# A change to a kernel

A Trainium2 kernel in raw Bass. Each change is traced through the code before it is run; then its result is given, and at the end why.

## The inputs

The reference program's inputs, by name, type and shape:

~~~text
x: float32 [6250, 128]
src: int32 [106250]
dst: int32 [106250]
edge_attr_3: float32 [106250, 3]
edge_attr_64: float32 [106250, 64]
edge_weight: float32 [106250]
L0_gnn_virt_h: float32 [1, 128]
L0_gnn_virt_edge_index: int32 [2, 1]
L0_gnn_Wq: float32 [128, 128]
L0_gnn_bq: float32 [128]
L0_gnn_Wk: float32 [128, 128]
L0_gnn_bk: float32 [128]
L0_gnn_Wv: float32 [128, 128]
L0_gnn_bv: float32 [128]
L1_gnn_W1n: float32 [128, 128]
L1_gnn_b1n: float32 [128]
L1_gnn_W2n: float32 [128, 128]
L1_gnn_b2n: float32 [128]
L1_gnn_W1e: float32 [64, 128]
L1_gnn_b1e: float32 [128]
L1_gnn_W2e: float32 [128, 128]
L1_gnn_b2e: float32 [128]
L1_gnn_gin_eps: float32 []
L1_gnn_rms_w: float32 [128]
L2_gnn_W_up0: float32 [32, 32]
L2_gnn_W_up1: float32 [32, 32]
L2_gnn_mlp_w0: float32 [8, 64]
L2_gnn_mlp_b0: float32 [64]
L2_gnn_mlp_w1: float32 [64, 64]
L2_gnn_mlp_b1: float32 [64]
L2_gnn_mlp_w2: float32 [64, 128]
L2_gnn_mlp_b2: float32 [128]
L2_gnn_W_out0: float32 [64, 32]
L2_gnn_W_out1: float32 [64, 32]
L3_gnn_W_src: float32 [128, 128]
L3_gnn_b_src: float32 [128]
L3_gnn_W_dst: float32 [128, 128]
L3_gnn_b_dst: float32 [128]
L3_gnn_W_v: float32 [128, 128]
L3_gnn_b_v: float32 [128]
~~~

## The kernel

This version passes the check below. Parts that the changes do not touch are left out, as marked.

~~~python
from contextlib import ExitStack
import concourse.bass as bass
from concourse import mybir
P = 128
N_NODES = 6250
N_EDGES = 106250
D = 128
BLOCK = 4
STREAMS = 4
X_TILES = 12
N_TILES = -(-N_NODES // P)
N_CHUNKS = -(-N_EDGES // P)
GROUP = 4
ROUND = 10
SPAN = 5
N_GROUPS = -(-(N_CHUNKS + N_TILES - 1) // (GROUP * ROUND)) * ROUND
N_ITEMS = GROUP * N_GROUPS
ITEM_TILES = -(-N_ITEMS // P)
ITEMS_PAD = ITEM_TILES * P
N_BLOCKS = -(-N_TILES // BLOCK)
LONG_ROUND, MSG_ROUND = 20, 16
LEAD0, LEAD2 = 7, 6
CHUNK_GROUPS = -(-N_CHUNKS // GROUP)
BEHIND = (N_TILES - 1 + GROUP - 1) // GROUP
# ... lines 25 to 28 left out
MUL, NB, RH = 32, 8, 64
SQ3 = 3.0 ** 0.5
AVG = 16.0
FAR = 1 << 20
STEP = 2.0 ** 106
# ... lines 34 to 37 left out
I32 = mybir.dt.int32
BF16 = mybir.dt.bfloat16
ALU = mybir.AluOpType
ACT = mybir.ActivationFunctionType
AX = mybir.AxisListType
DVE_ENGINE = mybir.EngineType.DVE
PE_ENGINE = mybir.EngineType.PE
# ... lines 45 to 50 stand in the diff
W2 = 256
W3 = 256
SIDE = 256
ACC_W = 3 * D
class Counter:
    def __init__(self, sem, by=1, base=0):
        self.sem, self.by, self.base, self.at, self.per, self.round = sem, by, base, 0, 0, 0
    def did(self, instruction):
        instruction.then_inc(self.sem, self.by)
        self.at += self.by
        return self, self.at
def wait(engine, *marks):
    last = {}
    for counter, at in marks:
        last[counter] = max(at, last.get(counter, 0))
    for counter, at in last.items():
        engine.wait_ge(counter.sem, counter.round * counter.per + (counter.base + at))
class Phase(ExitStack):
    def __init__(self, nc, tag, earlier):
        super().__init__()
        self.nc, self.tag, self.sems, self.earlier = nc, tag, [], earlier
    def sb(self, name, shape, dt=F32):
        return self.enter_context(self.nc.sbuf_tensor(f"{self.tag}_{name}", shape, dt))
    def sem(self, name):
        self.sems.append(self.nc.alloc_semaphore(f"{self.tag}_{name}"))
        return self.sems[-1]
    def end(self):
        self.earlier.extend(self.sems)
# ... lines 79 to 108 left out
def build(nc, a):
    PE, V, A, G, SP = nc.tensor, nc.vector, nc.scalar, nc.gpsimd, nc.sync
    ENGINES = (PE, V, A, G, SP)
    earlier, cleared = [], Counter(nc.alloc_semaphore("cleared"))
# ... lines 113 to 115 left out
    item_rows = dram("item_rows", [3, ITEMS_PAD], I32)
# ... lines 117 to 121 left out
    kv_t = dram("kv_t", [N_TILES * P, 2 * D])
    x1_t = dram("x1_t", [N_TILES * P, D + 1])
    up_t = dram("up_t", [N_TILES * P, D])
    fsv_t = dram("fsv_t", [N_TILES * P, 2 * D])
    def by_tile(table):
        return table.rearrange("(t p) d -> p t d", p=P)
    def carry(engine, sem):
        engine.sem_inc(sem, 1)
    def sb(ctx, name, shape, dt=F32):
        return ctx.enter_context(nc.sbuf_tensor(name, shape, dt))
    x = sb(root, "x", [P, N_TILES, D])
    acc = sb(root, "acc", [P, N_TILES, ACC_W])
    local = sb(root, "local", [P, ITEMS_PAD])
    src = sb(root, "src", [P, ITEMS_PAD + SPAN * GROUP], I32)
    inv_root_deg = sb(root, "inv_root_deg", [P, N_TILES])
    w_sdv, b_sdv = (sb(root, n, [P, 3 * D]) for n in ("w_sdv", "b_sdv"))
    src_c = sb(root, "src_c", [P, ITEM_TILES * P], I32)
    of_nodes = sb(root, "of_nodes", [P, 7, D])
    w2e, w1n, w2n, w_up, b2e, b2n, rms_w = (of_nodes[:, n, :] for n in range(7))
    w_out = sb(root, "w_out", [P, 2, D])
    b1n, eps1 = sb(root, "b1n", [P, 1]), sb(root, "eps1", [P, 1])
    ident = sb(root, "ident", [P, P])
    node_iota = sb(root, "node_iota", [P, P])
    ones_col = sb(root, "ones_col", [P, 1])
    tile_of = sb(root, "tile_of", [1, ITEMS_PAD], I32)
    node_step = sb(root, "node_step", [P, 1])
    banks = root.enter_context(nc.psum_tensor("banks", [P, 8, 512], F32))
    bank = [banks[:, i, :] for i in range(8)]
    def side(tiles):
        return acc[:, tiles, SIDE:SIDE + D]
    def vec_row(v):
        return v.rearrange("(a n) -> a n", a=1).to_broadcast([P, v.shape[0]])
    def vec_col(v):
        return v.rearrange("(n a) -> n a", a=1)
    def counters(ctx):
        return lambda name, by=1: Counter(ctx.sem(name), by)
    def tables(ctx, closing, loaded_x, loaded_qkv, made_ident, cleared_x, first_weights):
        w_qkv, b_qkv = first_weights
        make = counters(ctx)
        pe, v, act, g = make("pe"), make("v"), make("act"), make("g")
        dma = lambda name: make(name, 16)
        d_head, d_out, d_rows, d_tile, d_ints, d_chunks = (
            dma(n) for n in ("d_head", "d_out", "d_rows", "d_tile", "d_ints", "d_chunks"))
        firsts = sb(ctx, "firsts", [P, ITEM_TILES, 2], I32)
        lasts = sb(ctx, "lasts", [P, ITEM_TILES, 1], I32)
        m = v.did(V.memset(firsts[:], 0))
        m = v.did(V.memset(lasts[:], 0))
        wait(SP, m)
        whole = N_CHUNKS // P
        rest = N_CHUNKS - whole * P
        with nc.allow_non_contiguous_dma(reason="a few destinations of each chunk"):
            for to, cols in ((firsts, slice(0, 2)), (lasts, slice(P, P + 1))):
                of = a["int_rows"][:, cols]
# ... lines 175 to 182 stand in the diff
        for n, name in enumerate(("k", "v", "q")):
            A.dma_start(w_qkv[:, n * D:(n + 1) * D], a[f"L0_gnn_W{name}"]).then_inc(loaded_qkv, 16)
            A.dma_start(b_qkv[:, n * D:(n + 1) * D], vec_row(a[f"L0_gnn_b{name}"])).then_inc(loaded_qkv, 16)
        iota_i = sb(ctx, "iota_i", [P, ITEMS_PAD], I32)
        item_i = sb(ctx, "item_i", [P, ITEM_TILES], I32)
        m1 = g.did(G.iota(iota_i[:], pattern=[[1, ITEMS_PAD]], base=0, channel_multiplier=0))
        m2 = g.did(G.iota(item_i[:], pattern=[[P, ITEM_TILES]], base=0, channel_multiplier=1))
        ones, above = sb(ctx, "ones", [P, P]), sb(ctx, "above", [P, P])
        g.did(G.memset(ident[:], 0.0))
        g.did(G.memset(ones_col[:], 1.0))
        m3 = g.did(G.memset(ones[:], 1.0))
# ... lines 194 to 199 stand in the diff
        iota = sb(ctx, "iota", [P, ITEMS_PAD])
        item_no = sb(ctx, "item_no", [P, ITEM_TILES])
        wait(V, m1, m2)
        m_iota = v.did(V.tensor_copy(iota[:], iota_i[:]))
        m = v.did(V.tensor_copy(item_no[:], item_i[:]))
        v.did(V.tensor_copy(node_iota[:], iota_i[:, 0:P]))
        wait(V, m)
        v.did(V.tensor_scalar(node_step[:], item_no[:, 0:1], STEP, None, ALU.mult))
        yield V, 1.5
        tiles_i = sb(ctx, "tiles_i", [P, 3, ITEM_TILES], I32)
# ... lines 210 to 218 left out
        m = v.did(V.tensor_scalar(upto[:], tiles[:, 2, :], float(N_TILES - 1), 1.0, ALU.min, ALU.add))
        ma = v.did(V.memset(found_by[:, :, 0:1], 1.0))
        mb = v.did(V.scalar_tensor_tensor(out=found_by[:, :, 1:2], in0=tiles[:, 1, :].unsqueeze(2), scalar=-1.0,
                                          in1=tiles[:, 0, :].unsqueeze(2), op0=ALU.add, op1=ALU.subtract))
        mc = v.did(V.tensor_scalar(padding[:], item_no[:], float(N_CHUNKS), float(FAR), ALU.is_ge, ALU.mult))
        wait(V, m)
        m = v.did(V.tensor_tensor(count[:], upto[:], tiles[:, 1, :], ALU.subtract))
# ... lines 226 to 230 left out
        m_upto = v.did(V.tensor_tensor(upto[:], upto[:], count[:], ALU.subtract))
# ... lines 232 to 235 left out
        before = sb(ctx, "before", [P, ITEM_TILES])
# ... lines 237 to 241 left out
        for k in range(ITEM_TILES):
            yield V, 0.6
            m = v.did(V.tensor_scalar(hit[:, k, :], iota[:], before[:, k:k + 1], None, ALU.is_ge))
        yield PE, 6.0
        wait(PE, m, ma, mb)
        for n in range(ITEM_TILES):
            for k in range(ITEM_TILES):
                m = PE.matmul(bank[7][:, 2 * n:2 * n + 2], hit[:, k, n * P:(n + 1) * P], found_by[:, k, :],
                              start=(k == 0), stop=(k == ITEM_TILES - 1))
# ... lines 251 to 259 stand in the diff
        wait(V, m)
# ... lines 261 to 327 stand in the diff
            yield A, 0.7
            wait(A, m)
            copied[n % 2] = act.did(A.activation((local, src)[k][:, lo * P:hi * P], to, ACT.Copy))
        yield A, 1.0
        wait(A, rows_in)
        m = act.did(A.activation(rows_f[:], rows_i[:], ACT.Copy))
        for n, lo in enumerate((0, 4)):
            hi = min(lo + 4, ITEM_TILES)
            to = bank[6 + n][:, 0:(hi - lo) * P]
            yield PE, 1.0
            wait(PE, m, copied[n])
            for q in range(lo, hi):
                mt = PE.transpose(to[:, (q - lo) * P:(q - lo + 1) * P], rows_f[:, q, :], ident[:])
# ... lines 341 to 343 left out
            copied[n] = act.did(A.activation(src_c[:, lo * P:hi * P], to, ACT.Copy))
        yield V, 1.2
        wait(V, m_near)
        m_reset = v.did(V.tensor_tensor(reset[:], near[:, :, 0:P], near[:, :, 1:], ALU.subtract))
        v.did(V.memset(src[:, ITEMS_PAD:], 0))
        yield SP, 0.9
# ... lines 350 to 355 stand in the diff
    class Stream:
        def __init__(self, ctx, number, n_streams):
            self.ctx, self.number = ctx, number
            self.pe, self.v, self.act, self.g = (Counter(ctx.sem(f"{n}{number}")) for n in ("pe", "v", "act", "g"))
            self.out = Counter(ctx.sem(f"out{number}"), 16)
            self.small = self.sb("small", [P, 5, BLOCK])
            self.stats = self.sb("stats", [P, BLOCK, 6])
            self.mean_var = self.sb("mean_var", [P, BLOCK, 2])
            self.n_banks = 2 if n_streams <= STREAMS else 1
            self.bank = [bank[self.n_banks * number + n % self.n_banks] for n in range(2)]
        def sb(self, name, shape, dt=F32):
            return self.ctx.sb(f"{name}{self.number}", shape, dt)
        def start(self, block):
            self.first = block * BLOCK
            self.size = min(BLOCK, N_TILES - self.first)
            self.own = slice(self.first, self.first + self.size)
# ... lines 372 to 374 left out
        def enter(self, engine):
            if engine not in self.entered:
                self.entered.append(engine)
                wait(engine, *self.last_block)
        def rows_are_out(self, engine):
            wait(engine, *self.last_out)
        def flat(self, n):
            return self.bank[n][:, 0:self.size * P]
        def wide(self, n):
            return self.flat(n).rearrange("p (t d) -> p t d", d=P)
        def transpose(self, of, to, n, ready=()):
            yield PE, 0.14 * self.size
            self.enter(PE)
            wait(PE, *ready)
            for j in range(self.size):
                m = PE.transpose(self.bank[n][:, j * P:(j + 1) * P], of(j), ident[:])
            m = self.pe.did(m)
            yield A, 0.6
            self.enter(A)
            wait(A, m)
            return self.act.did(A.activation(sliced(to, self), self.wide(n), ACT.Copy))
        def project(self, pairs, n, ready):
            yield PE, 0.25 * self.size * len(pairs)
            wait(PE, *ready)
# ... lines 399 to 403 left out
        def inverse_root(self, of, factor, eps, ready):
            col, root_of = (self.small[:, n, 0:self.size] for n in (0, 1))
            yield V, 0.15
            wait(V, *ready)
            m = self.v.did(V.tensor_scalar(col, of, factor, eps, ALU.mult, ALU.add))
            yield A, 0.25
            self.enter(A)
# ... lines 411 to 415 left out
        def layernorm(self, z, to, ready):
            yield V, 0.35 * self.size
            wait(V, *ready)
            for j in range(self.size):
                m = self.v.did(V.bn_stats(self.stats[:, j, :], z[:, j, :]))
            wait(V, m)
            for j in range(self.size):
                m = self.v.did(V.bn_aggr(self.mean_var[:, j, :], self.stats[:, j, :]))
            m = yield from self.inverse_root(self.mean_var[:, 0:self.size, 1], 1.0, LN_EPS, [m])
            wait(V, m)
            m = self.v.did(V.scalar_tensor_tensor(out=self.small[:, 4, 0:self.size], in0=self.mean_var[:, 0:self.size, 0],
                                                  scalar=-1.0, in1=self.small[:, 0, 0:self.size], op0=ALU.mult,
                                                  op1=ALU.mult))
            yield A, 0.4 * self.size
            self.rows_are_out(A)
            wait(A, m)
            for j in range(self.size):
                m = self.act.did(A.activation(to(j), z[:, j, :], ACT.Identity, scale=self.small[:, 0, j:j + 1],
                                              bias=self.small[:, 4, j:j + 1]))
            return m
        def project3(self, xt, ready, w, bias, first, rest):
            done = []
            for j in range(self.size):
                ps = self.bank[j % 2]
                yield PE, 0.7
                before = 2 * (j - self.n_banks)
                wait(PE, *(ready if before < 0 else done[before:before + 2]))
                m = self.pe.did(PE.matmul(ps[:, 0:3 * D], xt[:, j, :], w, start=True, stop=True))
                yield V, 0.7
                if j == 0:
                    self.enter(V)
                    self.rows_are_out(V)
                wait(V, m)
# ... lines 449 to 455 stand in the diff
                    k.start(b)
                    yield from steps()
            def age(s):
                return chained[s].first if chained[s] else -1
            streams = [Stream(ctx, s, n_streams) for s in range(n_streams)]
            chained = [None] * bool(also) + streams
            closing = []
            chains = ([also(ctx, closing)] if also else []) + [blocks(k, make(k)) for k in streams]
            upcoming = [next(chain) for chain in chains]
            chain_free, engine_free = [0.0] * bool(also) + [begin] * n_streams, {e: 0.0 for e in ENGINES}
            while any(upcoming):
                at, _, s = min((max(chain_free[s], engine_free[step[0]]), age(s), s)
                               for s, step in enumerate(upcoming) if step)
                engine, weight = upcoming[s]
# ... lines 470 to 475 stand in the diff
            for e in ENGINES:
                wait(e, *closing)
            ctx.end()
    def spread(col, width=D):
# ... lines 480 to 491 stand in the diff
            def steps():
                yield PE, 0.1
                if k.first == 0:
                    PE.wait_ge(made_ident, 1)
                    PE.wait_ge(loaded_qkv, 96)
                for n in range(k.first // X_TILES, (k.first + k.size - 1) // X_TILES + 1):
                    PE.wait_ge(loaded_x[n], 16)
# ... lines 499 to 513 stand in the diff
            zs = k.sb("zs", [P, 2, BLOCK, HEADS0])
            def by_head(t):
                return t.rearrange("p t (h c) -> p t h c", h=HEADS0)
            def steps():
                deg, inv = k.small[:, 2, 0:k.size], inv_root_deg[:, k.own]
                yield V, 0.6
                k.enter(V)
                m = k.v.did(V.tensor_scalar(zs[:, 0, 0:k.size], acc[:, k.own, D:D + HEADS0], 1e-6, None, ALU.add))
                mb = k.v.did(V.tensor_scalar(deg, acc[:, k.own, D + HEADS0], 1.0, None, ALU.max))
                wait(V, m)
                m = k.v.did(V.reciprocal(zs[:, 1, 0:k.size], zs[:, 0, 0:k.size]))
                yield A, 0.25
                k.enter(A)
                wait(A, mb)
                ma = k.act.did(A.activation(k.small[:, 3, 0:k.size], deg, ACT.Sqrt))
                yield V, 0.7
                wait(V, m)
                m = k.v.did(V.tensor_tensor(by_head(sliced(z, k)), by_head(acc[:, k.own, 0:D]),
                                            zs[:, 1, 0:k.size].unsqueeze(3).to_broadcast([P, k.size, HEADS0, HDIM0]),
                                            ALU.mult))
                yield G, 1.4
                k.enter(G)
                wait(G, m)
                m = k.g.did(G.tensor_tensor(sliced(z, k), sliced(z, k), x[:, k.own, :], ALU.add))
                yield V, 0.4
                k.rows_are_out(V)
                wait(V, ma)
                mr = k.v.did(V.reciprocal(inv, k.small[:, 3, 0:k.size]))
                wait(V, mr)
                k.v.did(V.tensor_copy(t1[:, 0:k.size, 0:1], inv.unsqueeze(2)))
                m = yield from k.layernorm(z, lambda j: x[:, k.first + j, :], [m])
                yield G, 1.4
                k.rows_are_out(G)
                wait(G, m)
                m = k.g.did(G.tensor_tensor(t1[:, 0:k.size, 1:], x[:, k.own, :], tiles_of(b2e[:], k.size), ALU.add))
                yield A, 0.4 * k.size
                wait(A, m, mr)
                for j in range(k.size):
                    m = k.act.did(A.activation(t1[:, j, 1:], t1[:, j, 1:], ACT.Copy,
                                               scale=inv_root_deg[:, k.first + j:k.first + j + 1]))
                yield SP, 0.4
                wait(SP, m, (k.v, k.v.at))
                k.out.did(SP.dma_start(by_tile(x1_t)[:, k.own, :], sliced(t1, k)))
            return steps
        node_phase("after0", make, 7)
    def after1():
        def make(k):
            h, ht, z, xb, sq = (k.sb(n, [P, BLOCK, D]) for n in ("h", "ht", "z", "xb", "sq"))
            t2 = k.sb("t2", [P, BLOCK, D])
            def steps():
# ... lines 564 to 569 left out
                ready = yield from k.transpose(lambda j: acc[:, k.first + j, D:W1], ht, 0)
# ... lines 571 to 580 left out
                ready = yield from k.transpose(lambda j: h[:, j, :], ht, 0, [m])
                yield PE, 1.0
                wait(PE, ready)
# ... lines 584 to 587 left out
                m = k.act.did(A.activation(sliced(h, k).rearrange("p t d -> p (t d)"), k.flat(1), ACT.Relu,
                                           bias=b1n[:]))
# ... lines 590 to 609 left out
                ready = yield from k.transpose(lambda j: x[:, k.first + j, :], ht, 1, [m])
# ... lines 611 to 620 left out
    def after2():
        def make(k):
            ht, ht2, z = (k.sb(n, [P, BLOCK, D]) for n in ("ht", "ht2", "z"))
            t3 = k.sb("t3", [P, BLOCK, 2 * D])
            def steps():
# ... lines 626 to 637 left out
                ready = yield from k.transpose(lambda j: x[:, k.first + j, :], ht, 1, [m])
                done = yield from k.project3(ht, [ready], w_sdv[:], b_sdv, lambda j: t3[:, j, :],
                                             lambda j: side(k.first + j))
                yield SP, 0.4
                wait(SP, *done)
# ... lines 643 to 645 left out
    def after3():
# ... lines 647 to 649 left out
        def inverses(ctx, closing):
            make = counters(ctx)
# ... lines 652 to 657 left out
            ready = [act.did(A.activation(side(own), acc[:, own, 0:D], ACT.Ln, bias=tiny[:])) for own in blocks]
# ... lines 659 to 663 left out
        def make(k):
# ... lines 665 to 700 left out
    class EdgePass:
        def __init__(self, ctx, table, width, sums, slots=ROUND, fixed=(), sels=SPAN, own=0, turns=2, cleared=False,
                     source=src, half=SPAN, groups=N_GROUPS, reuse=ROUND, sel=None,
                     rows=None):
            self.ctx, self.sb, self.sem, self.table, self.sums = ctx, ctx.sb, ctx.sem, table, sums
# ... lines 706 to 717 left out
            self.s_rows = [self.sem(f"rows{u}") for u in range(slots)]
# ... lines 719 to 724 left out
            for to, of in fixed:
                SP.dma_start(to, of).then_inc(self.s_load, 16)
            self.loads = 16 * len(fixed)
            self.cleared = cleared
            if not cleared:
                V.memset(acc[:, :, 0:sums], 0.0).then_inc(self.zeroed, 1)
            if fixed:
                for e in (PE, V, A):
                    e.wait_ge(self.s_load, self.loads)
# ... lines 734 to 744 left out
        def gather(self, g, s_free, s_ahead=None, lead=0):
# ... lines 746 to 758 left out
            for i in range(GROUP):
                at = (g.u % self.per_round) * GROUP + i
                index = self.index[:, at:at + 1] if from_ring else self.source[:, g.n * GROUP + i:g.n * GROUP + i + 1]
                G.indirect_dma_start(out=self.rows[:, u, i, 0:self.width], out_offset=None, in_=self.table,
                                     in_offset=bass.IndirectOffsetOnAxis(ap=index, axis=0)
# ... lines 764 to 768 left out
        def have_rows(self, engine, g):
            engine.wait_ge(self.s_rows[g.at(self.slots)], (g.turn(self.slots) + 1) * 64)
# ... lines 771 to 779 left out
        def selector(self, in_place=False):
            away = None if in_place else self.sb("away", [P, GROUP, P])
            s_away = self.sem("away")
            def distance(g):
# ... lines 784 to 788 left out
                to = self.place_of_sel(g) if in_place else away
                for i in range(GROUP):
                    m = A.activation(to[:, i, :], node_iota[:], ACT.Abs,
                                     bias=local[:, ds(g.n * GROUP + i, 1)], scale=-1.0)
# ... lines 793 to 814 left out
        def add(self, i, s_scaled=None):
            def stage(g):
# ... lines 817 to 827 left out
                elif not self.cleared:
                    V.wait_ge(self.zeroed, 1)
                to = acc[:, ds(self.tiles_to[i], 1), 0:self.sums]
                V.tensor_tensor(to, to, bank[n_bank][:, col:col + self.sums].unsqueeze(1), ALU.add
                                ).then_inc(self.s_added[i], 1)
            return stage
        def tiles(self, g, engine):
            _, tiles = nc.values_load_multi_w_load_instructions(
                tile_of[0:1, ds(g.n * GROUP, GROUP)], engines=(engine,), min_val=0, max_val=N_TILES - 1,
                skip_runtime_bounds_check_because=CLIPPED)
            return tiles
        def run(self, stages, stored=()):
            pipeline(nc, stages, self.per_round, self.rounds)
            self.ctx.clear_earlier()
            cleared.did(G.drain())
            for e in ENGINES:
# ... lines 844 to 846 left out
                e.wait_ge(cleared.sem, cleared.at)
                e.wait_ge(self.s_added[GROUP - 1], N_GROUPS)
                carry(e, self.s_carry)
            self.ctx.end()
    def quad(b, width=P):
        return bank[b][:, 0:GROUP * width].rearrange("p (i d) -> p i d", i=GROUP)
    def of_chunks(stage):
# ... lines 854 to 860 stand in the diff
            clip = ps.sb("clip", [P, 2, GROUP * HEADS0])
            msg = ps.sb("msg", [P, SPAN, GROUP, W0])
            s_q, s_prod, s_dots, s_clip, s_score, s_msg, ones = (
                ps.sem(n) for n in ("q", "prod", "dots", "clip", "score", "msg", "ones"))
            near = ps.sb("near", [P, SPAN, GROUP, P + 1])
            apart, sel_t = ps.sb("apart", [P, GROUP, P]), ps.sb("sel_t", [P, 2, GROUP, P])
            minus_node = ps.sb("minus_node", [P, 1])
            s_near, s_kept = [ps.sem(f"near{u}") for u in range(SPAN)], [ps.sem(f"kept{u}") for u in range(2)]
            s_t, s_apart, ready = (ps.sem(n) for n in ("t", "apart", "ready"))
            distance, at_zero = ps.selector()
            V.tensor_scalar(minus_node[:], node_step[:], -1.0 / STEP, None, ALU.mult).then_inc(ready, 1)
            A.wait_ge(ready, 1)
            V.memset(msg[:, :, :, W0 - 1], 1.0).then_inc(ones, 1)
            PE.wait_ge(ones, 1)
            def gather(g):
# ... lines 876 to 878 left out
                SP.dma_start(near[:, g.at(SPAN)].rearrange("p i e -> p (i e)"),
                             near_d[ds(g.n, 1), :].to_broadcast([P, GROUP * (P + 1)])).then_inc(s_near[g.at(SPAN)], 16)
            def turn(g):
# ... lines 882 to 884 left out
                A.activation(apart[:], near[:, g.at(SPAN), :, 1:], ACT.Abs, bias=minus_node[:], scale=1.0 / STEP
# ... lines 886 to 890 left out
                A.activation(sel_t[:, g.r2], apart[:], ACT.Relu, bias=ones_col[:], scale=-1.0).then_inc(s_t, 1)
# ... lines 892 to 895 left out
            def queries_to_edges(g):
# ... lines 897 to 900 left out
                for i in range(GROUP):
                    m = PE.matmul(bank[B_Q[g.r2]][:, i * P:(i + 1) * P], sel_t[:, g.r2, i, :],
                                  side(ds(tiles[i], 1)).rearrange("p a d -> p (a d)"),
                                  start=True, stop=True)
                m.then_inc(s_q, 1)
            def products(g):
# ... lines 907 to 910 left out
                V.tensor_tensor(prod[:], ps.row(g)[:, :, 0:D], quad(B_Q[g.r2]), ALU.mult
# ... lines 912 to 918 left out
            def score(g):
# ... lines 920 to 926 left out
                of = clip[:, g.r2, :].rearrange("p (i h) -> p i h", i=GROUP)
                A.activation(msg[:, g.at(SPAN), :, D:D + HEADS0], of, ACT.Exp, scale=0.25)
                if g.old(2):
                    A.wait_ge(s_msg, g.upto(-2))
                A.activation(scores(g), of, ACT.Exp, scale=0.25).then_inc(s_score, 1)
            def scores(g):
                return bank[B_S[g.r2]][:, 0:GROUP * HEADS0].rearrange("p (i h) -> p i h", i=GROUP)
            def message(g):
                V.wait_ge(s_score, g.upto(0))
                V.tensor_tensor(msg[:, g.at(SPAN), :, 0:D].rearrange("p i (h c) -> p i h c", c=HDIM0),
                                ps.row(g)[:, :, D:2 * D].rearrange("p i (h c) -> p i h c", c=HDIM0),
                                scores(g).unsqueeze(3).to_broadcast([P, GROUP, HEADS0, HDIM0]),
                                ALU.mult).then_inc(s_msg, 1)
            def sums(g):
                PE.wait_ge(s_msg, g.upto(0))
                PE.wait_ge(ps.s_sel, g.upto(0))
                ps.scatter(g, lambda i: [(0, msg[:, g.at(SPAN), i, :])])
            raw = ps.sb("raw", [P, 2, MUL])
            loads = [(w_sdv[:, n * D:(n + 1) * D], a[f"W_{name}_t"]) for n, name in enumerate(("src", "v", "dst"))]
            loads += [(b_sdv[:, n * D:(n + 1) * D], vec_row(a[f"L3_gnn_b_{name}"])) for n, name in enumerate(("src", "v", "dst"))]
            loads += [(w2e[:], a["L1_gnn_W2e"]), (w1n[:], a["L1_gnn_W1n"]), (w2n[:], a["L1_gnn_W2n"]),
                      (b2e[:], vec_row(a["L1_gnn_b2e"])), (b2n[:], vec_row(a["L1_gnn_b2n"])),
                      (rms_w[:], vec_row(a["L1_gnn_rms_w"])), (b1n[:], vec_col(a["L1_gnn_b1n"])),
                      (eps1[:], a["gin_eps"].to_broadcast([P, 1])), (w_up[0:MUL, 0:MUL], a["L2_gnn_W_up0"])]
            loads += [(w_up[MUL + c:P:3, MUL + MUL * c:2 * MUL + MUL * c], a["L2_gnn_W_up1"]) for c in range(3)]
            loads += [(raw[rows, half, :], a[f"L2_gnn_W_{of}"]) for rows, half, of in (
                (slice(0, 2 * MUL), 0, "out0"), (slice(2 * MUL, P), 0, "out1"),
                (slice(0, 2 * MUL), 1, "out1"), (slice(2 * MUL, P), 1, "out1"))]
            s_w, s_made = ps.sem("w"), ps.sem("made")
            def load_weights(g):
                if isinstance(g.n, int):
                    for to, of in loads[2 * g.n:2 * g.n + 2]:
                        SP.dma_start(to, of).then_inc(s_w, 16)
            def make_weights(g):
                if not isinstance(g.n, int) or g.n != ROUND + 2:
                    return
                V.wait_ge(s_w, 16 * len(loads))
                V.tensor_scalar(w_up[:], w_up[:], MUL ** -0.5, None, ALU.mult).then_inc(s_made, 1)
                V.tensor_scalar(eps1[:], eps1[:], 1.0, None, ALU.add).then_inc(s_made, 1)
                scale = (2 * MUL) ** -0.5 / AVG
                V.tensor_scalar(w_out[0:2 * MUL, 0, 0:MUL], raw[0:2 * MUL, 0, :], scale, None, ALU.mult).then_inc(s_made, 1)
                for c, (lo, half) in enumerate(((2 * MUL, 0), (0, 1), (2 * MUL, 1))):
                    for row, factor in ((lo, scale * SQ3), (lo + MUL, scale)):
                        V.tensor_scalar(w_out[row:row + MUL, half, MUL + c:P:3], raw[row:row + MUL, half, :], factor,
                                        None, ALU.mult).then_inc(s_made, 1)
            ps.run([(0, gather), (2, queries_to_edges), (5, sums), (6, ps.add(0)), (4, message),
                    (6, ps.add(1)), (3, products), (6, ps.add(2)), (3, dot), (6, ps.add(3)), (3, score),
                    (2, keep), (1, turn), (3, distance), (3, at_zero), (0, load_weights), (0, make_weights)],
                   [(s_w, 16 * len(loads)), (s_made, 9), *((sem, N_GROUPS // 2 * 16) for sem in s_kept)])
    def edges1():
        with Phase(nc, "e1", earlier) as ctx:
            w1 = ctx.sb("w1", [ED + 1, D])
            slot_of = ctx.sb("slot", [1, ITEMS_PAD], I32)
            ATTRS = 4
            sel = side(slice(0, 8)).rearrange("p (s i) e -> p s i e", i=GROUP)
            attr = side(slice(8, 24))[0:ED + 1].rearrange("p (s i) e -> p s i e", i=GROUP)
            floats, squares, emb = side(slice(24, 28)), side(slice(28, 31)), side(slice(31, 39))
            norm, clipped, inside = (acc[:, t, SIDE:SIDE + D] for t in (39, 40, 41))
            ps = EdgePass(ctx, x1_t, D + 1, W1, own=D, sels=2, sel=sel, slots=LONG_ROUND, source=src_c, half=LONG_ROUND // 2,
                          groups=CHUNK_GROUPS, reuse=LONG_ROUND - BEHIND, fixed=
                          [(w1[0:ED, :], a["L1_gnn_W1e"]),
                           (w1[ED:ED + 1, :], a["L1_gnn_b1e"].rearrange("(a n) -> a n", a=1)),
                           (slot_of[:], item_rows[1:2, :])])
            SP.wait_ge(ps.s_load, ps.loads)
# ... lines 991 to 1017 left out
            def weighted(g):
                A.wait_ge(s_h, g.upto(0))
                ps.have_rows(A, g)
                for i in range(GROUP):
                    m = A.activation(ps.row(g)[:, i, D + 1:], bank[B_H[g.r2]][:, i * P:(i + 1) * P], ACT.Relu,
                                     scale=ps.row(g)[:, i, 0:1])
                m.then_inc(s_relu, 1)
            def sums(g):
                _, slots = nc.values_load_multi_w_load_instructions(
# ... lines 1027 to 1038 left out
            def radial(g):
# ... lines 1040 to 1055 left out
                for j in range(NB):
                    me = act.did(A.activation(emb[:, j, :], clipped, ACT.Square, scale=float(1 - NB),
                                              bias=node_iota[:, j:j + 1]))
# ... lines 1059 to 1090 left out
    def edges2():
        with Phase(nc, "e2", earlier) as ctx:
# ... lines 1093 to 1144 left out
            def silu1(g):
# ... lines 1146 to 1148 left out
                A.activation(h1[:, g.r2, :], hidden_bank(g, 0), ACT.Silu, bias=b0[:]).then_inc(s_silu1, 1)
# ... lines 1150 to 1154 left out
            def silu2(g):
# ... lines 1156 to 1158 left out
                for h in range(2):
                    units = slice(h * RH, (h + 1) * RH)
                    m = A.activation(h2[0:RH, g.r2, h * 2 * P:(h + 1) * 2 * P], hidden_bank(g, 1)[units, :], ACT.Silu,
                                     bias=b1[units, :])
# ... lines 1163 to 1181 left out
            def by_direction(g):
# ... lines 1183 to 1185 left out
                V.tensor_tensor(u_c, vectors(g), direction(g), ALU.mult).then_inc(s_u_c, 1)
# ... lines 1187 to 1212 left out
            def sums(g):
                _, slots = nc.values_load_multi_w_load_instructions(
# ... lines 1215 to 1225 left out
    def edges3():
        with Phase(nc, "e3", earlier) as ctx:
# ... lines 1228 to 1245 left out
            s_rise, s_shrink, s_gap, s_first, s_f, s_scaled, start, s_heads, spread_heads = (
                ps.sem(n) for n in ("rise", "shrink", "gap", "first", "f", "scaled", "start", "heads", "spread_heads"))
# ... lines 1248 to 1251 left out
            V.tensor_scalar(minus[:], ident[:], -1.0, None, ALU.mult).then_inc(start, 1)
# ... lines 1253 to 1261 left out
            V.tensor_scalar(firsts[:], bank[B_F][:, 0:N_GROUPS], 1.0 / STEP, None, ALU.mult).then_inc(start, 1)
# ... lines 1263 to 1295 left out
            def take(g):
# ... lines 1297 to 1299 left out
                A.activation(logit[:, g.at(SPAN), :], bank[B_A[g.r2]], ACT.Copy).then_inc(s_taken, 1)
            def leaky(g):
                V.wait_ge(s_taken, g.upto(0))
                V.scalar_tensor_tensor(out=logit[:, g.at(SPAN), :], in0=bank[B_A[g.r2]], scalar=0.2,
                                       in1=logit[:, g.at(SPAN), :], op0=ALU.mult, op1=ALU.max).then_inc(s_l, 1)
# ... lines 1305 to 1326 left out
            def shrinks(g):
# ... lines 1328 to 1330 left out
                A.activation(rise[:], top_before(g), ACT.Relu, bias=top[:, g.at(SPAN), 0:1], scale=-1.0).then_inc(s_rise, 1)
# ... lines 1332 to 1334 left out
                A.activation(shrink[:, g.r2:g.r2 + 1], rise[:], ACT.Exp, scale=-1.0).then_inc(s_shrink, 1)
# ... lines 1336 to 1344 left out
            def factors(g):
# ... lines 1346 to 1348 left out
                PE.transpose(bank[B_F][:, 0:D], at_first[:, g.r2, :], ident[:]).then_inc(s_f, 1)
            def scaled(g):
# ... lines 1351 to 1354 left out
                to = acc[:, ds(ps.tiles_to[0], 1), 0:W3].rearrange("p a (k d) -> p (a k) d", k=2)
# ... lines 1356 to 1373 left out
            def message(g):
                V.wait_ge(s_exp, g.upto(0))
                values = ps.row(g)[:, :, D:2 * D]
                V.tensor_tensor(values, values, quad(B_D[g.r2]), ALU.mult).then_inc(s_msg, 1)
# ... lines 1378 to 1403 left out
def kernel(**inputs):
# ... lines 1405 to 1413 left out
    dst = get("dst")
# ... lines 1415 to 1435 left out
~~~

## The check

Each version is built for the chip and then run in the instruction-level simulator with its race detector on. The run must end, and the outputs must be finite and agree with the reference within bounds. A version can fail by a data race, a semaphore race, a deadlock, NaN or inf, wrong values, a read of memory that it has not written, or a refusal by the build. The simulator fills memory that was never written with NaN and refuses most reads of bytes that still belong to an earlier tile.

## Change 1, to the kernel above

~~~diff
--- before.py
+++ after.py
@@ -45,6 +45,7 @@
 SP_ENGINE = mybir.EngineType.SP
 ds = bass.ds
 HAND_OVER = 0.15
+TO_INT = 1.5 * 2.0 ** 23
 CLIPPED = "the setup clips tiles and chunks to their tables"
 W0 = 128 + HEADS0 + 1
 W1 = 2 * D
@@ -175,8 +176,8 @@
                 d_head.did(SP.dma_start(to[:, 0:whole, :], of[0:whole * P, :].rearrange("(q p) k -> p q k", p=P)))
                 heads_in = d_head.did(SP.dma_start(to[0:rest, whole, :], of[whole * P:N_CHUNKS, :]))
         for lo, sem in zip(range(0, FULL_TILES, X_TILES), loaded_x):
-            SP.dma_start(x[:, lo:lo + X_TILES, :],
-                         a["x"][lo * P:(lo + X_TILES) * P, :].rearrange("(t p) d -> p t d", p=P)).then_inc(sem, 16)
+            (SP if lo else A).dma_start(x[:, lo:lo + X_TILES, :], a["x"][lo * P:(lo + X_TILES) * P, :]
+                                        .rearrange("(t p) d -> p t d", p=P)).then_inc(sem, 16)
         G.memset(x[:, FULL_TILES:, :], 0.0).then_inc(cleared_x, 1)
         SP.wait_ge(cleared_x, 1)
         SP.dma_start(x[0:REST, FULL_TILES, :], a["x"][FULL_TILES * P:N_NODES, :]).then_inc(loaded_x[-1], 16)
@@ -194,6 +195,7 @@
         wait(G, m3)
         G.affine_select(out=ident[:], in_=ident[:], compare_op=ALU.not_equal, fill=1.0,
                         base=0, pattern=[[-1, P]], channel_multiplier=1).then_inc(made_ident, 1)
+        g.did(G.memset(acc[:, :, 0:W0], 0.0))
         m_above = g.did(G.affine_select(out=above[:], in_=ones[:], compare_op=ALU.is_gt, fill=0.0,
                                         base=0, pattern=[[1, P]], channel_multiplier=-1))
         cleared = [g.did(G.memset(to[:], 0.0)) for to in (w_up, w_out)]
@@ -251,9 +253,11 @@
         m = pe.did(m)
         found = sb(ctx, "found", [P, ITEM_TILES, 2])
         chunk, tile = (sb(ctx, n, [P, ITEM_TILES]) for n in ("chunk", "tile"))
-        item_tab = sb(ctx, "item_tab", [P, 4, ITEM_TILES], I32)
+        chunk_i = sb(ctx, "chunk_i", [P, ITEM_TILES], I32)
+        row_tab = sb(ctx, "row_tab", [P, 3, ITEM_TILES])
+        row_i = sb(ctx, "row_i", [3 * ITEM_TILES, P], I32)
         wraps = sb(ctx, "wraps", [P, 2, ITEM_TILES])
-        tile_base = sb(ctx, "tile_base", [P, ITEM_TILES])
+        tile_base, near_base = (sb(ctx, n, [P, ITEM_TILES]) for n in ("tile_base", "near_base"))
         yield V, 1.0
         wait(V, m)
         m = v.did(V.tensor_copy(found[:].rearrange("p q k -> p (q k)"), bank[7][:, 0:2 * ITEM_TILES]))
@@ -261,67 +265,68 @@
         ma = v.did(V.tensor_scalar(chunk[:], found[:, :, 0], -1.0, None, ALU.add))
         mb = v.did(V.tensor_tensor(tile[:], found[:, :, 1], item_no[:], ALU.add))
         wait(V, ma, mb)
-        v.did(V.tensor_copy(item_tab[:, 1, :], chunk[:]))
-        v.did(V.tensor_scalar(item_tab[:, 0, :], tile[:], float(N_TILES - 1), None, ALU.min))
-        m_tab = v.did(V.tensor_scalar(tile_base[:], tile[:], float(P), None, ALU.mult))
-        m = v.did(V.memset(wraps[:], 0.0))
-        wait(V, m)
+        m_chunk = v.did(V.tensor_copy(chunk_i[:], chunk[:]))
+        v.did(V.tensor_scalar(row_tab[:, 0, :], tile[:], float(N_TILES - 1), None, ALU.min))
+        v.did(V.tensor_scalar(tile_base[:], tile[:], -float(P), None, ALU.mult))
+        m_bases = v.did(V.tensor_scalar(near_base[:], tile[:], -float(P) * STEP, None, ALU.mult))
         for n, slots in enumerate((LONG_ROUND * GROUP, MSG_ROUND * GROUP)):
-            for wrap in range(slots, N_CHUNKS, slots):
-                m = v.did(V.scalar_tensor_tensor(out=wraps[:, n], in0=chunk[:], scalar=float(wrap), in1=wraps[:, n],
-                                                 op0=ALU.is_ge, op1=ALU.add))
-                wait(V, m)
-            m_slots = v.did(V.scalar_tensor_tensor(out=item_tab[:, 2 + n, :], in0=wraps[:, n], scalar=float(-slots),
-                                                   in1=chunk[:], op0=ALU.mult, op1=ALU.add))
+            m = v.did(V.tensor_scalar(wraps[:, n], chunk[:], 1.0 / slots, 0.5 / slots - 0.5, ALU.mult, ALU.add))
+            wait(V, m)
+            m = v.did(V.tensor_scalar(wraps[:, n], wraps[:, n], TO_INT, None, ALU.add))
+            wait(V, m)
+            m = v.did(V.tensor_scalar(wraps[:, n], wraps[:, n], TO_INT, None, ALU.subtract))
+            wait(V, m)
+            m_rows = v.did(V.scalar_tensor_tensor(out=row_tab[:, 1 + n, :], in0=wraps[:, n], scalar=float(-slots),
+                                                  in1=chunk[:], op0=ALU.mult, op1=ALU.add))
         ints = sb(ctx, "ints", [P, ITEM_TILES, 2 * P + 2], I32)
         rows_i, rows_f = (sb(ctx, n, [P, ITEM_TILES, P], t) for n, t in (("rows_i", I32), ("rows_f", F32)))
         m = g.did(G.memset(rows_i[:], 0))
         yield G, 9.0
-        wait(G, m_tab)
+        wait(G, m_chunk)
         for q in range(ITEM_TILES):
             ints_in = d_ints.did(G.indirect_dma_start(
                 out=ints[:, q, :], out_offset=None, in_=a["int_rows"],
-                in_offset=bass.IndirectOffsetOnAxis(ap=item_tab[:, 1, q:q + 1], axis=0)))
+                in_offset=bass.IndirectOffsetOnAxis(ap=chunk_i[:, q:q + 1], axis=0)))
         yield SP, 0.8
         wait(SP, m)
         d_chunks.did(SP.dma_start(rows_i[:, 0:N_CHUNKS // P, :], a["int_rows"][0:N_CHUNKS // P * P, P + 2:]
                                 .rearrange("(q p) e -> p q e", p=P)))
         rows_in = d_chunks.did(SP.dma_start(rows_i[0:N_CHUNKS % P, N_CHUNKS // P, :],
                                           a["int_rows"][N_CHUNKS // P * P:N_CHUNKS, P + 2:]))
-        yield SP, 5.0
-        wait(SP, m_tab, m_slots)
-        with nc.allow_non_contiguous_dma(reason="a small table, once"):
-            d_tile.did(SP.dma_start(item_rows[0, :].rearrange("(q p) -> p q", p=P), item_tab[:, 0, :]))
-            for n in (1, 2):
-                m = d_tile.did(SP.dma_start(item_rows[n, :].rearrange("(q p) -> p q", p=P), item_tab[:, 1 + n, :]))
-        wait(SP, m)
-        tile_in = d_rows.did(SP.dma_start(tile_of[:], item_rows[0:1, :]))
-        dst = sb(ctx, "dst", [P, ITEM_TILES, P + 2])
+        yield PE, 0.3
+        wait(PE, m_rows)
+        m = pe.did(PE.transpose(bank[6][0:3 * ITEM_TILES, 0:P], row_tab[:].rearrange("p n q -> p (n q)"), ident[:]))
+        yield A, 0.3
+        wait(A, m)
+        m_row = act.did(A.activation(row_i[:], bank[6][0:3 * ITEM_TILES, 0:P], ACT.Copy))
+        yield SP, 0.5
+        wait(SP, m_row)
+        rows_out = d_tile.did(SP.dma_start(item_rows.rearrange("n (q p) -> (n q) p", p=P), row_i[:]))
         by_item = sb(ctx, "by_item", [P, 2, ITEM_TILES, P])
         near = sb(ctx, "near", [P, ITEM_TILES, P + 1])
         reset = sb(ctx, "reset", [P, ITEM_TILES, P], BF16)
-        yield V, 2.2
-        wait(V, ints_in)
-        mb = v.did(V.tensor_copy(dst[:], ints[:, :, 0:P + 2]))
-        ms = v.did(V.tensor_copy(by_item[:, 1], ints[:, :, P + 2:]))
-        yield V, 2.8
-        wait(V, mb)
+        yield A, 1.0
+        wait(A, ints_in)
+        ms = act.did(A.activation(by_item[:, 1], ints[:, :, P + 2:], ACT.Copy))
+        yield A, 2.6
+        wait(A, m_bases)
         for q in range(ITEM_TILES):
-            m_near = v.did(V.tensor_scalar(near[:, q, :], dst[:, q, 0:P + 1], tile_base[:, q:q + 1], STEP,
-                                           ALU.subtract, ALU.mult))
-            m = v.did(V.tensor_scalar(by_item[:, 0, q, :], dst[:, q, 1:P + 1], tile_base[:, q:q + 1], None,
-                                      ALU.subtract))
-        m_items = m
+            m_items = act.did(A.activation(by_item[:, 0, q, :], ints[:, q, 1:P + 1], ACT.Identity,
+                                           bias=tile_base[:, q:q + 1]))
+        yield A, 2.6
+        for q in range(ITEM_TILES):
+            m_near = act.did(A.activation(near[:, q, :], ints[:, q, 0:P + 1], ACT.Identity,
+                                          bias=near_base[:, q:q + 1], scale=STEP))
         yield SP, 0.5
         wait(SP, m_near)
         d_out.did(SP.dma_start(near_d.rearrange("g (i e) -> (g i) e", i=GROUP)
                                .rearrange("(q p) e -> p q e", p=P), near[:]))
-        copied = [None, None]
+        copied = [m_row, m_row]
         for n, (k, lo) in enumerate(((1, 0), (0, 0), (1, 4), (0, 4))):
             hi = min(lo + 4, ITEM_TILES)
             to = bank[6 + n % 2][:, 0:(hi - lo) * P]
             yield PE, 1.0
-            wait(PE, m_items, ms, *([copied[n % 2]] if n >= 2 else []))
+            wait(PE, m_items, ms, copied[n % 2])
             for q in range(lo, hi):
                 m = PE.transpose(to[:, (q - lo) * P:(q - lo + 1) * P], by_item[:, k, q, :], ident[:])
             m = pe.did(m)
@@ -350,6 +355,9 @@
         wait(SP, m_reset)
         d_out.did(SP.dma_start(reset_d.rearrange("g (i e) -> (g i) e", i=GROUP)
                                .rearrange("(q p) e -> p q e", p=P), reset[:]))
+        yield SP, 0.3
+        wait(SP, rows_out)
+        tile_in = d_rows.did(SP.dma_start(tile_of[:], item_rows[0:1, :]))
         closing += [(d_out, d_out.at), tile_in, *cleared, *copied]
     def sliced(t, k):
         return t[:, 0:k.size]
@@ -449,7 +457,25 @@
                 done.append(self.v.did(V.tensor_tensor(first(j), ps[:, 0:2 * D], bias[:, 0:2 * D], ALU.add)))
                 done.append(self.v.did(V.tensor_tensor(rest(j), ps[:, 2 * D:3 * D], bias[:, 2 * D:3 * D], ALU.add)))
             return done
-    def node_phase(tag, make, n_streams=STREAMS, also=None, begin=0.0):
+        def project2(self, xt, ready, w, bias, to):
+            done = []
+            for j in range(0, self.size, 2):
+                n = min(2, self.size - j)
+                ps = self.bank[1 - j // 2 % 2]
+                yield PE, 0.45 * n
+                wait(PE, *ready)
+                for k in range(n):
+                    m = PE.matmul(ps[:, k * 2 * D:(k + 1) * 2 * D], xt(j + k), w, start=True, stop=True)
+                m = self.pe.did(m)
+                yield V, 0.35 * n
+                if j == 0:
+                    self.enter(V)
+                    self.rows_are_out(V)
+                wait(V, m)
+                done.append(self.v.did(V.tensor_tensor(to[:, j:j + n, :], ps[:, 0:n * 2 * D].rearrange("p (t d) -> p t d", t=n),
+                                                       tiles_of(bias, n), ALU.add)))
+            return done
+    def node_phase(tag, make, n_streams=STREAMS, also=None, begin=0.0, late=None):
         with Phase(nc, tag, earlier) as ctx:
             def blocks(k, steps):
                 for b in range(k.number, N_BLOCKS, n_streams):
@@ -470,6 +496,10 @@
                 engine_free[engine] = at + weight
                 chain_free[s] = at + weight + HAND_OVER
                 upcoming[s] = next(chains[s], None)
+            if late:
+                for e in (PE, V):
+                    wait(e, *[(c, c.at) for k in streams for c in (k.pe, k.v, k.act)])
+                late(ctx)
             for k in streams:
                 for e in ENGINES:
                     wait(e, *[(c, c.at) for c in (k.pe, k.v, k.act, k.g, k.out) if c.at])
@@ -480,12 +510,27 @@
         return col.unsqueeze(2).to_broadcast([P, col.shape[1], width])
     def tiles_of(row, n):
         return row.unsqueeze(1).to_broadcast([P, n, row.shape[1]])
+    def project_own(ctx, w, bias):
+        pe, v = Counter(ctx.sem("pe_own")), Counter(ctx.sem("v_own"))
+        done = []
+        for b in range(N_BLOCKS):
+            own = slice(b * BLOCK, min((b + 1) * BLOCK, N_TILES))
+            n = own.stop - own.start
+            to = bank[b % 8][:, 0:n * P]
+            if b >= 8:
+                wait(PE, done[b - 8])
+            for j in range(n):
+                m = PE.matmul(to[:, j * P:(j + 1) * P], side(own.start + j), w, start=True, stop=True)
+            m = pe.did(m)
+            wait(V, m)
+            done.append(v.did(V.tensor_tensor(side(own), to.rearrange("p (t d) -> p t d", t=n), tiles_of(bias, n), ALU.add)))
+        wait(PE, done[-1])
     def project0():
         loaded_x = [nc.alloc_semaphore(f"loaded_x{n}") for n in range(FULL_TILES // X_TILES + 1)]
         loaded_qkv, made_ident, cleared_x = (nc.alloc_semaphore(n) for n in ("loaded_qkv", "made_ident", "cleared_x"))
         first_weights = []
         def make(k):
-            xt, kv = k.sb("xt", [P, BLOCK, D]), k.sb("kv", [P, BLOCK, 2 * D])
+            kv = k.sb("kv", [P, BLOCK, 2 * D])
             if not first_weights:
                 first_weights.extend(k.sb(n, [P, 3 * D]) for n in ("w_qkv", "b_qkv"))
             w_qkv, b_qkv = first_weights
@@ -499,15 +544,15 @@
                 if k.first == 0:
                     yield V, 0.1
                     V.wait_ge(loaded_qkv, 96)
-                ready = yield from k.transpose(lambda j: x[:, k.first + j, :], xt, 0)
-                done = yield from k.project3(xt, [ready], w_qkv[:], b_qkv, lambda j: kv[:, j, :],
-                                             lambda j: side(k.first + j))
+                ready = yield from k.transpose(lambda j: x[:, k.first + j, :], side(k.own), 0)
+                done = yield from k.project2(lambda j: side(k.first + j), [ready], w_qkv[:, 0:2 * D], b_qkv[:, 0:2 * D], kv)
                 yield SP, 0.4
                 wait(SP, *done)
                 k.out.did(SP.dma_start(by_tile(kv_t)[:, k.own, :], sliced(kv, k)))
             return steps
         node_phase("proj0", make, 3, lambda ctx, closing: tables(ctx, closing, loaded_x, loaded_qkv, made_ident, cleared_x,
-                                                        first_weights), 10.0)
+                                                        first_weights), 6.0,
+                   lambda ctx: project_own(ctx, first_weights[0][:, 2 * D:], first_weights[1][:, 2 * D:]))
     def after0():
         def make(k):
             z, t1 = k.sb("z", [P, BLOCK, D]), k.sb("t1", [P, BLOCK, D + 1])
@@ -854,7 +899,7 @@
         return lambda g: None if isinstance(g.n, int) and g.n >= CHUNK_GROUPS else stage(g)
     def edges0():
         with Phase(nc, "e0", earlier) as ctx:
-            ps = EdgePass(ctx, kv_t, 2 * D, W0)
+            ps = EdgePass(ctx, kv_t, 2 * D, W0, cleared=True)
             B_Q, B_S = (4, 5), (6, 7)
             prod = ps.sb("prod", [P, GROUP, D])
             dots = ps.sb("dots", [P, GROUP * HEADS0])
~~~

### Trace

1. Hunks in order.
 - `TO_INT` is added.
 - The first x load (`lo` = 0) moves to the A queue.
 - G clears `acc[:, :, 0:W0]`.
 - `item_tab` becomes `chunk_i`, `row_tab`, `row_i`; `near_base` is new.
 - The wrap loop becomes scale, round, subtract. The row table goes through a PE transpose in bank 6. `by_item` and `near` move to A, and `copied` starts as `m_row`.
 - The `tile_of` load moves to the end of `tables`.
 - `project2`, `late` and `project_own` (all 8 banks) are added; `xt` goes, `side(k.own)` takes its place; `begin` goes from 10.0 to 6.0.
 - `edges0` gets `cleared=True`.

2. Rounding. Is `wraps` still floor(chunk / slots)? For 80 slots the offset is 0.5/80 - 0.5 = -0.49375. Chunk 0 gives -0.494, rounded to 0; chunk 79 gives 0.49375, to 0; chunk 80 gives 0.506, to 1; chunk 830 gives 9.88, to 10. For 64 slots, 830 gives 12.48, to 12. The old loops also end at 10 and 12 wraps. The distance from a half is at least 0.006, far above fp32 error, and `TO_INT` has spacing 1. Each in-place stage has `wait(V, m)` before the next. Closed.

3. Row table. `row_tab` viewed as [128, 21] is transposed into `bank[6][0:21, 0:128]`, copied to `row_i` [21, 128] and stored to `item_rows` as `(n q) p`, so row 7n+q, column p is item 128q+p, as before. N_CHUNKS = 831, N_GROUPS = 220, ITEM_TILES = 7, so 21 rows. `wait(PE, m_rows)` covers all three rows, since every V write before it counts on `v`. `rows_out` is waited on before `tile_of` is read back, and `tile_in` stays in `closing`. Right.

4. ACT forms. `near` was (dst - 128 tile) * STEP; it is now dst * STEP + near_base with near_base = -128 tile * STEP. STEP is a power of two, so the result is the same, and 896 * 128 * 2^106 is below 2^123. `wait(A, ints_in)` and `wait(A, m_bases)` precede the reads. A [P, 1] bias with an immediate scale is a legal ACTIVATE. `chunk_i` is written by V and G waits on `m_chunk`.

5. The clear of `acc`. Columns 0:W0 end below 256, where `side` begins, so the streams' writes do not meet it. It counts on `g` before `cleared`, which is in `closing`; every engine waits there, so V in `edges0` adds onto zeros. The x load on A keeps `loaded_x[0]` at 16. Closed.

6. `project2`. With 3 streams, stream s owns banks 2s and 2s+1. The transpose uses its bank 0; j = 0 writes bank 1, and j = 2 writes bank 0 after `ready`, which marks the A copy out of bank 0. Two matmuls of 256 columns fill the 512 fp32 of a bank. Does the second `start=True` spoil the first? By the Trainium skill's PSUM page the clear takes bits, not data, and nothing accumulates, so no. The lhsT is `side(k.first + j)`, written by the A copy just waited on.

7. `project_own`, own data. Before it, PE and V wait on every stream's `pe`, `v` and `act`, so `side` is complete and banks 0 to 5 are read out. V overwrites `side(own)` only after `wait(V, m)` on that block's matmuls. For b = 8 to 12, `wait(PE, done[b - 8])` frees banks 0 to 4. Good.

8. `project_own`, banks 6 and 7. `bank[b % 8]` with b = 6 and 7 takes banks 6 and 7. Those belong to no stream; they belong to `tables`. Who last reads them? `copied[n] = act.did(A.activation(src_c[:, lo * P:hi * P], to, ACT.Copy))` with `to = bank[6 + n][...]`, n = 0 and 1. That `act` is the counter made inside `tables`, not `k.act`. The `late` wait names only `(k.pe, k.v, k.act)`. `wait(e, *closing)`, which holds `*copied`, is issued after `late(ctx)`.

9. Does something else order PE behind those two copies? PE's own last waits in `tables` are `wait(PE, m, copied[n])`, where `copied[n]` is the earlier `local` copy and `m` the `rows_f` copy; both precede the `src_c` copies. V's last wait there is on `m_near`, earlier still. For b = 6 and 7 there is no `done` wait. One path remains: ACT is strict FIFO, so a stream's last `k.act` mark would cover the `src_c` copies if that activation was issued after them.

10. The order of issue comes from the list scheduler. `tables` from its printed weights, with 0.15 per hand-over: V 1.65; seven hits 5.25, to 6.9; PE 6.15, to 13.05; V 1.15, to 14.2; G 9.15, to 23.35; SP, PE, A, SP 2.5, to 25.85; A 1.15 + 2.75 + 2.75, to 32.5; SP 0.65, to 33.15; four PE/A pairs of 2.0, to 41.15; A 1.15, to 42.3. Two more PE steps of 1.15 and their copies put the last copy at about 45 to 46 before any contention and before whatever yields lie in the left-out lines. Each shared PE step adds up to 0.9 more.

11. The streams start at 6.0. A full block costs PE 0.1 + 0.56 + 1.8 = 2.46; 12 of these and a block of one tile (0.69) make 30.2. With 6.3 of PE time for `tables` that ends near 42.5, and up to four or five transposes of `tables` can push it to about 47. A lone block chain takes 6.06 against 7.4 of PE for three, so PE is the bound. The last stream activation is block 12's transpose copy, followed by a matmul of 0.45, V and SP, so it falls before the stream end.

12. Comparison. The same contention delays `tables` by several steps' residue, and the left-out lines after `tiles_i` can only lengthen it, so its last copies land around 48 to 52 against roughly 43 to 46 for the last `k.act`. The estimate is not exact, but the copies most likely follow. Then `k.act` says nothing of them, and PE's matmuls into banks 6 and 7 are unordered with A's reads of the same banks. The Trainium skill's PSUM page calls a TensorE write against a ScalarE read in one bank and quadrant a collision.

13. Remaining places. Emission follows the generators' own order, so no wait precedes its producer in a cycle; stream 0's PE wait on `loaded_qkv` is issued first among streams by age. Dropping `xt` frees space. The `pe_own` and `v_own` marks are waited on by V and PE, and `edges0` reads `side` on PE after `wait(PE, done[-1])`.

14. Weighing. Arithmetic, shapes and clears hold. The open fault is the reuse of banks 6 and 7 before `closing` is waited on; only a lucky issue order on A would cover it. The forecast is a data race on PSUM between PE's own-projection matmuls and A's `src_c` copies.

Verdict before the run: it fails with a data race (chance of passing: 24 in 100).

### Result

The version failed with a data race.

~~~text
PsumBankConflict: PSUM bank conflict (core 0): PE WRITE(banks) and the earlier Activation READ(banks) both use PSUM bank 6, partitions 0-31, and nothing orders them: the earlier instruction is Activation instruction #42 and engine PE is only synchronized with Activation instructions through #41.
Prior Instruction I-606 : ACT Activation wait:S[proj0_pe]>=8 out=[dt.int32@src_c_set:[[896, 128], [1, 512]]] in=[dt.float32@banks_set+3072:[[4096, 128], [1, 512]], 0, 1, 0] func=ActivationFunctionType.Copy  update:S[proj0_act]++1
Current Instruction I-688 :  PE Matmult out=[dt.float32@banks_set+3072:[[4096, 128], [1, 128]]] in=[dt.float32@proj0_w_qkv0_set+256:[[384, 128], [1, 128]], dt.float32@acc_set+9472:[[18816, 128], [1, 128]]] start_tensor_calc=True stop_tensor_calc=True tile_size=(128, 128) tile_position=(0, 0) 
~~~

## Trying a fix

Steps 8 and 9 found this fault: I-606 on `proj0_act` is the `src_c` copy reading bank 6, and I-688 is the `project_own` matmul into it. PE knows Activation through #41, one short of #42. PE needs `*closing` before `late(ctx)`; that covers bank 7 too.

~~~diff
--- before.py
+++ after.py
@@ -499,5 +499,5 @@
             if late:
                 for e in (PE, V):
-                    wait(e, *[(c, c.at) for k in streams for c in (k.pe, k.v, k.act)])
+                    wait(e, *closing, *[(c, c.at) for k in streams for c in (k.pe, k.v, k.act)])
                 late(ctx)
             for k in streams:
~~~

`closing` holds both final `copied` marks, so PE passes the A reads of banks 6 and 7 before `project_own` writes them. All producers of these marks are issued before `late(ctx)`, and none depends on it, so no deadlock arises. No space or count changes. The remaining risk is a second fault hidden behind the conflict, such as the clearing of `pe_own` and `v_own` or the later use of `side` in `edges0`. Chance of passing: 86 in 100.

The patched version failed with a data race.

~~~text
RaceCondition: Single-core race (core 0)
WRITE(e0_rows) without proper synchronization with prior op READ(proj0_w_qkv0) which is PE instruction #180, but this WRITE is only synchronized with PE instructions through #171. The current op is SDMA packets on SWDGE queue 0 (qPoolDynamic) engines 0,1,2,3,4,5,6,7,8,9,10,11,12,13,14,15 (#12 on engine 0).
Prior Instruction I-672 :  PE Matmult out=[dt.float32@banks_set+1024:[[4096, 128], [1, 128]]] in=[dt.float32@proj0_w_qkv0_set+256:[[384, 128], [1, 128]], dt.float32@acc_set+3328:[[18816, 128], [1, 128]]] start_tensor_calc=True stop_tensor_calc=True tile_size=(128, 128) tile_position=(0, 0) 
[cut]
~~~

### A second try, on top of the first

The bank 6 conflict is gone; a second fault that it hid now shows. I-672 is PE instruction #180, a `project_own` matmul that reads `proj0_w_qkv0`. The Phase frees that space, and `e0_rows` is then written by SDMA packets on queue 0 (qPoolDynamic), ordered only after PE through #171. After `late(ctx)` every engine waits on stream counters and `closing`, but neither holds `pe_own` or `v_own`; only PE waits on `done[-1]`. G can therefore start the gathers of `edges0` while matmuls still read the weights. V's reads of `b_qkv` have the same gap. A repair must give all engines the last marks of both counters. Returning them into `closing` does so at the existing wait, which also replaces PE's own one. The message is cut after the prior instruction.

~~~diff
--- before.py
+++ after.py
@@ -500,5 +500,5 @@
                 for e in (PE, V):
                     wait(e, *closing, *[(c, c.at) for k in streams for c in (k.pe, k.v, k.act)])
-                late(ctx)
+                closing += late(ctx)
             for k in streams:
                 for e in ENGINES:
@@ -525,5 +525,5 @@
             wait(V, m)
             done.append(v.did(V.tensor_tensor(side(own), to.rearrange("p (t d) -> p t d", t=n), tiles_of(bias, n), ALU.add)))
-        wait(PE, done[-1])
+        return [m, done[-1]]
     def project0():
         loaded_x = [nc.alloc_semaphore(f"loaded_x{n}") for n in range(FULL_TILES // X_TILES + 1)]
~~~

Every engine now passes the last matmul and the last bias add before the phase ends, so no write of `edges0` can meet reads of `w_qkv` or `b_qkv`, and PE still sees the finished `side`. All waits follow their producers, so no deadlock is added, and space is unchanged. What remains is a fault further on in `edges0` or later, for instance around the `acc` clear, which neither run has reached. Chance of passing: 87 in 100.

The patched version passed the check.

The second run passed, so the two patches together cure both faults; it was not run on a chip. Neither hunk of the second patch ran alone. Waiting on all of `closing` before `late(ctx)` orders more than the two `copied` marks would: PE and V also wait for the `d_out` stores and `tile_in`, which gives up the overlap of `project_own` with them. All 8 banks stay in use. The second try asks for more than the rule needs: V waits for the last matmul before its last add, so `done[-1]` alone covers `m`, and only the engines whose later work reuses the space need the order. What the first try says of clearing the two semaphores rests on `clear_earlier`, which is not printed, and no message named it.

## Why change 1 failed

By the Trainium skill's PSUM page, a TensorE write and a ScalarE read of one bank and quadrant at once raise PSUM_COLLISION, and the read mostly returns wrong data. A chip is harmed when the two overlap, and also when the matmul writes the bank before the copy has read it, since `src_c` would then be copied from the new products. The kernel before had no `project_own` and waited on `closing` before the next phase.

The second rule is about freed space: when a phase gives up an SBUF tensor, whoever next writes those bytes has to be ordered after its last reader. Before the change the readers of `w_qkv` and `b_qkv` counted on stream counters, on which every engine waits before `ctx.end()`. `project_own` brought in readers on counters that this wait did not name. On a chip, a gather that lands before the last matmuls have read would put node rows in place of the weights.

The trace in hindsight. Steps 8 and 9 decided the first fault. Step 9 is false in "`copied[n]` is the earlier `local` copy". In `((1, 0), (0, 0), (1, 4), (0, 4))`, the n % 2 = 0 entries have k = 1, which is `src` in `(local, src)[k]`; so `copied[0]` is a `src` copy and only `copied[1]` a `local` one. Both precede the `src_c` copies, so the conclusion stands.

Steps 10 to 12 rested on left-out yields and estimated times; the first message settled their doubt for bank 6. Bank 7 is likely exposed the same way, though no message named it; the patched version orders both.

Step 13 notes that V and PE wait on the `pe_own` and `v_own` marks, and does not ask about the other engines. G's gathers in `edges0` had no such wait, so step 14 was wrong to count the reuse of banks 6 and 7 as the one open fault.

To carry over. When work is added before a phase's closing wait and writes PSUM banks, list the last reader of each bank and check that some wait, direct or through other engines, orders the new write after it; here the reader counts on the `act` of `tables`, and no wait on a stream's `k.act` reached it. Then check that whatever in the next phase writes the space that the added work used is ordered after that work; naming its last marks in the closing wait of every engine is one way.
